# A change to a kernel

A Trainium2 kernel in raw Bass. Each change is traced through the code before it is run; then its result is given, and at the end why.

## The inputs

From the reference program:

~~~python
kernel_name = 'mk_gps_d2_gnn_r32_3c14df'
~~~

The reference program's inputs, by name, type and shape:

~~~text
x: float32 [3125, 256]
src: int32 [50000]
dst: int32 [50000]
L0_gnn_W: float32 [256, 256]
L0_gnn_att_src: float32 [256]
L0_gnn_att_dst: float32 [256]
L0_gnn_bias: float32 [256]
L0_gnn_W_ih: float32 [1024, 256]
L0_gnn_W_hh: float32 [1024, 256]
L0_mix_w_qkv: float32 [256, 768]
L0_mix_b_qkv: float32 [768]
L0_mix_kln_g: float32 [32]
L0_mix_kln_b: float32 [32]
L0_mix_vln_g: float32 [32]
L0_mix_vln_b: float32 [32]
L0_mix_w1: float32 [256, 256]
L0_mix_b1: float32 [256]
L0_mix_w2: float32 [256, 256]
L0_mix_b2: float32 [256]
L0_ffn_gate_w: float32 [256, 8]
L0_ffn_gate_b: float32 [8]
L0_ffn_W1: float32 [8, 256, 512]
L0_ffn_b1: float32 [8, 512]
L0_ffn_W2: float32 [8, 512, 256]
L0_ffn_b2: float32 [8, 256]
L1_gnn_W: float32 [256, 256]
L1_gnn_attn_l: float32 [8, 32]
L1_gnn_attn_r: float32 [8, 32]
L1_mix_Wqkv: float32 [256, 768]
L1_mix_Wproj: float32 [256, 256]
L1_mix_bproj: float32 [256]
L1_mix_ln_g: float32 [256]
L1_mix_ln_b: float32 [256]
L1_mix_Wg1: float32 [256, 64]
L1_mix_bg1: float32 [64]
L1_mix_Wg2: float32 [64, 256]
L1_mix_bg2: float32 [256]
L1_ffn_Wg: float32 [256, 8]
L1_ffn_bg: float32 [8]
L1_ffn_W1: float32 [8, 256, 512]
L1_ffn_b1: float32 [8, 512]
L1_ffn_W2: float32 [8, 512, 256]
L1_ffn_b2: float32 [8, 256]
~~~

## The kernel

This version passes the check below. Parts that the changes do not touch are left out, as marked.

~~~python
from contextlib import ExitStack
import concourse.bass as bass
from concourse import mybir
F32 = mybir.dt.float32
I32 = mybir.dt.int32
ALU = mybir.AluOpType
ACT = mybir.ActivationFunctionType
AX = mybir.AxisListType
MAX = bass.bass_isa.ReduceOp.max
N, E = 3125, 50000
P, NT = 125, 25
D = 256
KD = D // 128
HEADS, HC = 8, 32
NE, HID = 8, 512
KH = HID // 128
EPS = 1e-5
SLOPE = 0.2
# ... lines 19 to 23 left out
WIN = 2
GE = WIN * 128
NG = (E + NT * (GE - 1)) // GE + 1
# ... lines 27 to 33 left out
        self.eng, self.sem, self.per = eng, sem, per
# ... lines 35 to 47 left out
    def sem(self, name):
        self.sems.append(self.nc.alloc_semaphore(name))
        return self.sems[-1]
# ... lines 51 to 61 left out
def valid(t):
    return not isinstance(t, int) or 0 <= t < NT
def pipelined(eng, body, lag, slots=2):
# ... lines 65 to 75 left out
def row_of(t3, t):
    return t3[:, bass.ds(t, 1), :].rearrange("p a d -> p (a d)")
# ... lines 78 to 105 left out
def edge_tables(nc, m, src, dst, x, jobs):
    with Stage(nc) as c:
        def sb(n, s, d=F32):
            return c.enter_context(nc.sbuf_tensor(n, s, d))
        def sem(n):
            return c.sem(n)
# ... lines 112 to 131 left out
        loaded, chain, counted, summed = sem("edge_loaded"), sem("edge_chain"), sem("edge_counted"), sem("edge_summed")
        joined, stored, setup, tabled, turned = sem("edge_joined"), sem("edge_stored"), sem("edge_setup"), sem("edge_tabled"), sem("edge_turned")
# ... lines 134 to 136 left out
        with nc.Block() as block:
# ... lines 138 to 212 left out
            def _(pe):
# ... lines 214 to 217 left out
                for h in range(2):
                    for x in range(2):
                        at = (h * 2 + x) * 128
# ... lines 221 to 223 left out
def order_edges(nc, m, c, unordered, pairs, dstf, first):
    def sb(n, s, d=F32):
        return c.enter_context(nc.sbuf_tensor("order_" + n, s, d))
# ... lines 227 to 234 left out
    low_set, chain, owned, ranked, placed, moved, gone, go = [
        c.sem("order_" + n) for n in ("low_set", "chain", "owned", "ranked", "placed", "moved", "gone", "go")]
    def flags(eng):
        _, r = nc.values_load_multi_w_load_instructions(unordered[0:1, 0:2], engines=[eng.engine], min_val=0, max_val=P)
# ... lines 239 to 308 left out
    def sb(n, s):
        return c.enter_context(nc.sbuf_tensor(n, s, F32))
# ... lines 311 to 352 left out
def weights0_turned(nc, m):
    wn, an, gn = m.wn, m.an, m.gn
    with Stage(nc) as c2:
        mean = c2.enter_context(nc.sbuf_tensor("w0_mean", [128, 2 * HEADS], F32))
        turned, kept, chain = [c2.sem("w0_" + n) for n in ("turned", "kept", "chain")]
        with nc.Block() as block:
            @block.tensor
            def _(pe):
# ... lines 361 to 367 left out
                for k in range(KD):
                    for u in range(6):
                        at = 2 + 2 * k + u // 4
# ... lines 371 to 388 left out
def load_edges(nc, m, eng, edges_in, lo, hi):
    S = len(edges_in)
    def load(b, first):
        _, e0 = nc.values_load_multi_w_load_instructions(m.gtab[0:1, 1, bass.ds(b * S, S)], engines=[eng.engine],
                                                         min_val=0, max_val=E)
# ... lines 394 to 403 left out
def edge_columns(nc, m):
    with Stage(nc) as c, nc.sbuf_tensor("edge_tiles", [1, NG], F32) as tiles, nc.Block() as block:
        copied, spread, chain = c.sem("edge_tiles_copied"), c.sem("edge_tiles_spread"), c.sem("edge_local_chain")
# ... lines 407 to 420 left out
class GateHidden:
    def __init__(self, nc, m, c):
        def sb(n, s):
            return c.enter_context(nc.sbuf_tensor("gate_" + n, s, F32))
# ... lines 425 to 428 left out
        (self.chain, self.varred, self.powered, self.rows3, self.turned, self.scaled, self.made, self.bent) = [
            c.sem("gate_" + n) for n in ("chain", "varred", "powered", "rows3", "turned", "scaled", "made", "bent")]
# ... lines 431 to 442 left out
    def vector(self, v, t, s):
        m = self.m
        if valid(t):
            wait_count(v, self.turned, t - 1)
            v.tensor_scalar(self.x3[:, s, :], row_of(m.xs, t), self.scale3[:, bass.ds(t, 1)], self.shift3[:, bass.ds(t, 1)],
                            ALU.mult, ALU.add).then_inc(self.rows3, 1)
        if valid(t - 1):
            v.wait_ge(self.turned, t)
# ... lines 451 to 455 left out
    def tensor(self, pe, t, s):
        m = self.m
        if valid(t):
# ... lines 459 to 462 left out
            ins.then_inc(self.turned, 1)
# ... lines 464 to 474 left out
def node_tables(nc, m, tag, H, with_gate=False, edge_part=None):
    W = D + 2 * H
    C = 5
    with Stage(nc) as c:
        def sb(n, s):
            return c.enter_context(nc.sbuf_tensor(tag + n, s, F32))
        def sem(n):
            return c.sem(tag + n)
# ... lines 483 to 485 left out
        chain, normed, added, turned, staged, rowed, row_kept, ones_set, stored = [
            sem(n) for n in ("_chain", "_normed", "_added", "_turned", "_staged", "_rowed", "_row_kept", "_ones_set", "_stored")]
        edges_in = [sem(f"_edges_in{s}") for s in range(8)] if edge_part else []
        gate = GateHidden(nc, m, c) if with_gate else None
        with nc.Block() as block:
# ... lines 491 to 495 left out
            def _(v):
                if with_gate:
                    gate.vector_start(v)
                v.scalar_tensor_tensor(shift[:, :], m.mean[:, :], -1.0, m.rstd[:, :], ALU.mult, ALU.mult).then_inc(chain, 1)
                v.wait_ge(chain, 1)
                if H == 1:
                    v.memset(m.acc[:, :, D + 1:D + 2], 1.0).then_inc(ones_set, 1)
                def body(t, s):
                    if valid(t):
                        wait_count(v, turned, t - 1)
                        v.tensor_scalar(xn[:, s, :], row_of(m.xs, t), m.rstd[:, bass.ds(t, 1)], shift[:, bass.ds(t, 1)],
                                        ALU.mult, ALU.add).then_inc(normed, 1)
                    if valid(t - 3):
                        v.wait_ge(rowed, t - 2)
                        v.tensor_copy(row_of(m.adm[:, :, 0:H], t - 3), m.bank[3 - s][0:P, D + H:W])
                        v.tensor_copy(row_of(m.acc[:, :, 0:D + H], t - 3), m.bank[3 - s][0:P, 0:D + H]).then_inc(row_kept, 1)
                    if valid(t) and not with_gate:
                        v.wait_ge(normed, t + 1)
                        x_t = row_of(m.xs, t)
                        v.tensor_tensor(x_t, x_t, xn[:, s, :], ALU.add).then_inc(added, 1)
# ... lines 516 to 519 left out
            def _(a):
                def body(t, s):
                    if valid(t):
                        a.wait_ge(turned, t + 1)
                        wait_count(a, rowed, t - 1)
                        a.activation(xst[:, s, :, :], by_feature(m.bank[s]), ACT.Copy)
                        a.activation(m.xT[:, :, tile_cols(t)], by_feature(m.bank[s]), ACT.Copy).then_inc(staged, 1)
                    if with_gate:
                        gate.scalar(a, t, s)
                pipelined(a, body, 3 if with_gate else 0)
            @block.tensor
            def _(pe):
                def body(t, s):
                    if valid(t):
                        pe.wait_ge(normed, t + 1)
                        wait_count(pe, staged, t - 1)
                        for k in range(KD):
                            ins = pe.transpose(m.bank[s][:, k * 128:k * 128 + P], xn[:, s, k * 128:(k + 1) * 128], m.ident[0:P, 0:P])
                        ins.then_inc(turned, 1)
                    if valid(t - 2):
                        pe.wait_ge(staged, t - 1)
# ... lines 541 to 548 left out
            def _(sp):
# ... lines 550 to 553 left out
                for i in range(0, NT, C):
                    sp.wait_ge(row_kept, i + C)
                    sp.dma_start(m.table[H].rearrange("(t p) w -> p t w", p=P)[:, i:i + C, :],
                                 m.acc[:, i:i + C, 0:table_width(H)]).then_inc(stored, 16)
                sp.wait_ge(stored, 16 * (NT // C))
def score_bounds(nc, m, tag, H):
    with Stage(nc) as c:
        def sb(n, s, d=F32):
            return c.enter_context(nc.sbuf_tensor(tag + n, s, d))
        def sem(n):
            return c.sem(tag + n)
# ... lines 565 to 571 left out
        chain, ended, maxed, zed, exped = [sem(n) for n in ("_chain", "_ended", "_maxed", "_zed", "_exped")]
# ... lines 573 to 596 left out
        with nc.Block() as block:
            @block.vector
            def _(v):
                if H == 1:
                    k = Chain(v, zed, 0)
                    k.link(v.tensor_tensor(z[:, :, :], asrc, adm_a, ALU.add))
                    k.link(v.tensor_scalar(es[:, :, :], z[:, :, :], SLOPE, None, ALU.mult))
                    k.link(v.tensor_tensor(z[:, :, :], z[:, :, :], es[:, :, :], ALU.max))
                    v.tensor_tensor(z[:, :, :], z[:, :, :], adm_m, ALU.subtract).then_inc(zed, 1)
                    v.wait_ge(exped, 1)
                    with v.Fori(0, NT // 5) as b:
                        for u in range(5):
                            row = row_of(m.acc[:, :, 0:D + 2], b * 5 + u)
                            v.tensor_scalar(row, row, row_of(es, b * 5 + u), None, ALU.mult)
                else:
                    v.memset(m.acc[:, :, :], 0.0)
            @block.scalar
            def _(a):
                if H == 1:
                    a.wait_ge(zed, 4)
                    a.activation(es[:, :, :], z[:, :, :], ACT.Exp).then_inc(exped, 1)
def own_maxima(nc, m, c, tag, H, far):
    def sb(n, s, d=F32):
        return c.enter_context(nc.sbuf_tensor(tag + "_own" + n, s, d))
    def sem(n):
        return c.sem(tag + "_own" + n)
    idx = sb("_idx", [128, WIN], I32)
    rows = sb("_rows", [128, WIN, table_width(H)])
    one = sb("_one", [128, WIN, P])
    push = sb("_push", [P, WIN * 128])
    wide = sb("_wide", [128, WIN, P])
    cand = sb("_cand", [P, WIN * 128])
# ... lines 629 to 631 left out
    chain, hot, turned, fetched, widened, spread, bound, go = [
        sem(n) for n in ("_chain", "_hot", "_turned", "_fetched", "_widened", "_spread", "_bound", "_go")]
    adm_a, adm_m = m.adm[:, :, 0:H], m.adm[:, :, H:2 * H]
    def flag(eng):
        _, r = nc.values_load_multi_w_load_instructions(far[0:1, 0:1], engines=[eng.engine], min_val=0, max_val=1)
        return r[0]
    with nc.Block() as block:
        @block.gpsimd
        def _(pool):
            with pool.If(flag(pool) > 0):
                with pool.Fori(0, NG) as g:
                    pool.wait_ge(hot, g + 1)
                    pool.sem_inc(go, 1)
                    for w in range(WIN):
                        pool.indirect_dma_start(rows[:, w, :], None, m.table[H],
                                                bass.IndirectOffsetOnAxis(ap=idx[:, w:w + 1], axis=0)).then_inc(fetched, 16)
        @block.tensor
        def _(pe):
            with pe.If(flag(pe) > 0):
                with pe.Fori(0, NG) as g:
                    pe.wait_ge(hot, g + 1)
                    for w in range(WIN):
                        ins = pe.transpose(m.bank[0][0:P, w * 128:(w + 1) * 128], one[:, w, :], m.ident[:, :])
                    ins.then_inc(turned, 1)
                    for h in range(H):
                        pe.wait_ge(widened, g * H + (h + 1))
                        for w in range(WIN):
                            ins = pe.matmul(m.bank[1][0:P, w * 128:(w + 1) * 128], wide[:, w, :], m.ident[:, :], start=True, stop=True)
                        ins.then_inc(spread, 1)
        @block.vector
        def _(v):
            with v.If(flag(v) > 0):
                k = Chain(v, chain, 1)
                k.step(0)
                if H == 1:
                    k.link(v.tensor_copy(best[:, :, :], m.acc[:, :, D:D + 1]))
                else:
                    k.link(v.memset(best[:, :, :], -FLOOR))
                k = Chain(v, chain, 1 + WIN + 1 + H * (WIN + 3))
                with v.Fori(0, NG) as g:
                    k.step(g)
                    k.base = k.base + 1
                    _, tile = nc.values_load_multi_w_load_instructions(m.gtab[0:1, 0, bass.ds(g, 1)], engines=[v.engine],
                                                                       min_val=0, max_val=NT - 1)
                    k.link(v.tensor_copy(idx[:, :], m.eall[:, bass.ds(g * 4, 4)].rearrange("p (w x) -> p w x", x=2)[:, :, 0]))
                    for w in range(WIN):
                        k.link(v.tensor_scalar(one[:, w, :], m.count[:, :], m.local[:, bass.ds(g * WIN + w, 1)], None, ALU.is_equal))
                    v.sem_inc(hot, 1)
                    v.wait_ge(turned, g + 1)
                    k.link(v.tensor_scalar(push[:, :], m.bank[0][0:P, 0:WIN * 128], -1.0, FLOOR, ALU.add, ALU.mult))
                    v.wait_ge(fetched, g * (16 * WIN) + 16 * WIN)
                    for h in range(H):
                        for w in range(WIN):
                            k.link(v.tensor_scalar(wide[:, w, :], m.ones[:, 0:P], rows[:, w, D + h:D + h + 1], None, ALU.mult))
                        v.sem_inc(widened, 1)
                        v.wait_ge(spread, g * H + (h + 1))
                        k.link(v.tensor_tensor(cand[:, :], m.bank[1][0:P, 0:WIN * 128], push[:, :], ALU.add))
                        k.link(v.tensor_reduce(top[:, :], cand[:, :], AX.X, ALU.max))
                        mine = row_of(best[:, :, h:h + 1], tile[0])
                        k.link(v.tensor_tensor(mine, mine, top[:, :], ALU.max))
                    k.close()
                k = Chain(v, bound, 3)
                k.link(v.tensor_tensor(adm_m, adm_a, best[:, :, :], ALU.add))
# ... lines 695 to 713 stand in the diff
            wts = sb("_wts", [128, 2, PW, 1])
            won = sb("_won", [128, 2, PW, P])
        else:
            msg = sb("_msg", [128, 2, PW, D + H])
# ... lines 718 to 869 stand in the diff
        def sb(n, s):
            return c.enter_context(nc.sbuf_tensor("cell_" + n, s, F32))
        def sem(n):
            return c.sem("cell_" + n)
        rden = sb("rden", [P, NT])
        hb = sb("hb", [P, 2, D])
        hbT = sb("hbT", [128, 2, KD, P])
        gio = sb("gio", [P, 2, 2 * D])
        gg = sb("gg", [P, 2, D])
        cc = sb("cc", [P, 2, D])
        tc = sb("tc", [P, 2, D])
        inv, agged, tanhed, turned, kept, gated, acted = sem("inv"), sem("agged"), sem("tanhed"), sem("turned"), sem("kept"), sem("gated"), sem("acted")
        celled, ctanhed, hid, addd = sem("celled"), sem("ctanhed"), sem("hid"), sem("addd")
        with nc.Block() as block:
            @block.vector
            def _(v):
                v.reciprocal(rden[:, :], m.acc[:, :, D + 1]).then_inc(inv, 1)
                v.wait_ge(inv, 1)
                def body(t, s):
                    if valid(t - 5):
                        v.wait_ge(ctanhed, t - 4)
                        v.tensor_tensor(cc[:, 1 - s, :], gio[:, 1 - s, D:2 * D], tc[:, 1 - s, :], ALU.mult).then_inc(hid, 1)
                    if valid(t):
                        wait_count(v, turned, t - 1)
                        v.scalar_tensor_tensor(hb[:, s, :], row_of(m.acc[:, :, 0:D], t), rden[:, bass.ds(t, 1)], m.gbias[:, :],
                                               ALU.mult, ALU.add).then_inc(agged, 1)
                    if valid(t - 5):
                        v.wait_ge(hid, t - 4)
                        x = row_of(m.xs, t - 5)
                        v.tensor_tensor(x, x, cc[:, 1 - s, :], ALU.add).then_inc(addd, 1)
                    if valid(t - 6):
                        wait_count(v, addd, t - 5)
                        v.bn_stats(row_of(m.stats, t - 6), row_of(m.xs, t - 6))
                    if valid(t - 3):
                        v.wait_ge(acted, t - 2)
                        wait_count(v, addd, t - 4)
# ... lines 906 to 908 left out
            def _(a):
                def body(t, s):
# ... lines 911 to 918 left out
                    if valid(t - 1):
                        a.wait_ge(turned, t)
                        wait_count(a, gated, t - 2)
                        a.activation(hbT[:, 1 - s, :, :], by_feature(m.bank[1 - s]), ACT.Copy).then_inc(kept, 1)
# ... lines 923 to 927 left out
            def _(pe):
                def body(t, s):
                    if valid(t - 1):
                        pe.wait_ge(tanhed, t)
                        wait_count(pe, kept, t - 2)
                        for k in range(KD):
                            ins = pe.transpose(m.bank[1 - s][:, k * 128:k * 128 + P], hb[:, 1 - s, k * 128:(k + 1) * 128], m.ident[0:P, 0:P])
                        ins.then_inc(turned, 1)
                    if valid(t - 2):
                        pe.wait_ge(kept, t - 1)
# ... lines 938 to 944 left out
def mix0_keys(nc, m):
    G = 2 * HEADS
    with Stage(nc) as c:
        def sb(n, s):
            return c.enter_context(nc.sbuf_tensor("keys_" + n, s, F32))
        def sem(n):
            return c.sem("keys_" + n)
# ... lines 952 to 957 left out
        xstaged, made, biased, squared, reduced, varred, powered, normed, summed, zeroed = [
            sem(n) for n in ("staged", "made", "biased", "squared", "reduced", "varred", "powered", "normed", "summed", "zeroed")]
        norm_chain, kept = sem("norm_chain"), sem("kept")
        edges_in = [sem(f"edges_in{s}") for s in range(8)]
        with nc.Block() as block:
# ... lines 963 to 966 left out
            def _(a):
                def body(t, s):
                    if valid(t):
                        wait_count(a, made, t - 1)
                        a.activation(xst[:, s % 2, :, :], m.xT[:, :, tile_cols(t)], ACT.Copy).then_inc(xstaged, 1)
                    if valid(t - 1):
                        a.wait_ge(biased, t)
                        wait_count(a, reduced, t - 2)
                        a.activation(sq[:, (s - 1) % 2, :], kv[:, (s - 1) % 4, :], ACT.Square).then_inc(squared, 1)
                pipelined(a, body, 1, 4)
            @block.tensor
            def _(pe):
                pe.wait_ge(zeroed, 1)
                pe.matmul(m.bank[2][:, 0:D], zeros[:, :], zeros[:, :].unsqueeze(1).to_broadcast([P, KD, 128]), start=True, stop=False)
                def body(t, s):
                    if valid(t):
                        pe.wait_ge(xstaged, t + 1)
                        wait_count(pe, biased, t - 1)
                        for k in range(KD):
                            ins = pe.matmul(m.bank[s % 2][0:P, :], xst[:, s % 2, k, :], m.wkv[:, k, :], start=(k == 0), stop=(k == KD - 1))
                        ins.then_inc(made, 1)
                    if valid(t - 4):
                        o = s
                        pe.wait_ge(normed, t - 3)
                        for k in range(KD):
                            ins = pe.matmul(m.bank[2][:, k * 128:(k + 1) * 128], kv[:, o, k * 128:(k + 1) * 128],
                                            kv[:, o, D + k * 128:D + (k + 1) * 128], start=False, stop=False, skip_group_check=True)
                        ins.then_inc(summed, 1)
                pipelined(pe, body, 4, 4)
                pe.matmul(m.bank[2][:, 0:D], zeros[:, :], zeros[:, :].unsqueeze(1).to_broadcast([P, KD, 128]),
                          start=False, stop=True).then_inc(summed, 1)
            @block.gpsimd
            def _(pool):
                def body(t, s):
                    pool.wait_ge(varred, t + 1)
                    wait_count(pool, norm_chain, (t - 2) * 2 + 1)
                    pool.tensor_tensor(rs[:, s, :], var[:, s, :], m.half[0:P, 0:G], ALU.pow).then_inc(powered, 1)
                pipelined(pool, body, 0)
            @block.vector
            def _(v):
# ... lines 1007 to 1009 left out
                def body(t, s):
# ... lines 1011 to 1015 left out
                    if valid(t - 3):
                        v.wait_ge(powered, t - 2)
                        v.tensor_tensor(grouped(kv[:, o3, :]), grouped(kv[:, o3, :]),
                                        rs[:, o3 % 2, :].unsqueeze(2).to_broadcast([P, G, HC]), ALU.mult).then_inc(norm_chain, 1)
# ... lines 1020 to 1025 left out
                    if valid(t):
                        v.wait_ge(made, t + 1)
                        wait_count(v, summed, t - 3)
# ... lines 1029 to 1033 left out
                v.wait_ge(summed, NT + 1)
                v.tensor_scalar(m.kv[:, :, :].rearrange("p k n -> p (k n)"), m.bank[2][:, 0:D], 1.0 / N, None, ALU.mult).then_inc(kept, 1)
                v.wait_ge(kept, 1)
                v.tensor_tensor(m.kv[:, :, :], m.kv[:, :, :], m.headmask[:, :].unsqueeze(1).to_broadcast([128, KD, 128]), ALU.mult)
def mix0_queries(nc, m):
    with Stage(nc) as c:
        def sb(n, s):
            return c.enter_context(nc.sbuf_tensor("query_" + n, s, F32))
        def sem(n):
            return c.sem("query_" + n)
# ... lines 1044 to 1047 left out
        with nc.Block() as block:
# ... lines 1049 to 1077 left out
            def _(a):
                def body(t, s):
                    if valid(t):
                        a.wait_ge(queried, t + 1)
                        wait_count(a, mixed, t - 1)
                        for k in range(KD):
                            ins = a.activation(qT[:, s, k, :], m.bank[s][:, k * 128:k * 128 + P], ACT.Identity, bias=m.bq[:, k:k + 1])
                        ins.then_inc(qkept, 1)
                    if valid(t - 2):
                        a.wait_ge(hidden, t - 1)
                        a.activation(m.xT[:, :, tile_cols(t - 2)], by_feature(m.bank[4 + s]), ACT.Copy).then_inc(hkept, 1)
# ... lines 1089 to 1091 left out
                def body(t, s):
                    v.wait_ge(mixed, t + 1)
                    wait_count(v, hidden, t - 1)
                    v.tensor_tensor(ret[:, s, :, :], by_feature(m.bank[2 + s]), m.xT[:, :, tile_cols(t)], ALU.add).then_inc(returned, 1)
                pipelined(v, body, 0)
def mix0_out(nc, m):
    with Stage(nc) as c:
        def sb(n, s):
            return c.enter_context(nc.sbuf_tensor("mixout_" + n, s, F32))
        def sem(n):
            return c.sem("mixout_" + n)
        hT = sb("hT", [128, 2, KD, P])
        bent, made, biased, added = [sem(n) for n in ("bent", "made", "biased", "added")]
        edges_in = [sem(f"edges_in{s}") for s in range(8)]
        with nc.Block() as block:
# ... lines 1107 to 1111 left out
                def body(t, s):
                    wait_count(a, made, t - 1)
                    for k in range(KD):
                        ins = a.activation(hT[:, s, k, :], m.xT[:, k, tile_cols(t)], ACT.Gelu, bias=m.b1[:, k:k + 1])
                    ins.then_inc(bent, 1)
                pipelined(a, body, 0)
            @block.tensor
            def _(pe):
                def body(t, s):
                    pe.wait_ge(bent, t + 1)
                    wait_count(pe, added, t - 1)
                    for k in range(KD):
                        ins = pe.matmul(m.bank[s][0:P, 0:D], hT[:, s, k, :], m.w2[:, k, :], start=(k == 0), stop=(k == KD - 1))
                    ins.then_inc(made, 1)
# ... lines 1126 to 1128 left out
                def body(t, s):
                    x = row_of(m.xs, t)
                    v.tensor_tensor(x, x, m.b2[:, :], ALU.add).then_inc(biased, 1)
                    v.wait_ge(biased, t + 1)
                    v.wait_ge(made, t + 1)
                    v.tensor_tensor(x, x, m.bank[s][0:P, 0:D], ALU.add).then_inc(added, 1)
                pipelined(v, body, 0)
def experts(nc, m, tag, gw, gb, W1, b1, W2, b2, weighted, jobs, out):
    B, C = 5, 5
# ... lines 1138 to 1140 left out
    with Stage(nc) as c:
        def sb(n, s, d=F32):
            return c.enter_context(nc.sbuf_tensor(tag + n, s, d))
        def sem(n):
            return c.sem(tag + n)
# ... lines 1146 to 1156 left out
        one = [sb(f"_one{i}", [P, NT, NE]) for i in range(2)]
        both = sb("_both", [P, NT, NE])
# ... lines 1159 to 1165 left out
        count = sb("_count", [128, NE])
# ... lines 1167 to 1200 left out
        def halves(u, x):
            at = (u % 2 * 2 + x) * C
# ... lines 1203 to 1205 left out
        chain, numbered, normed, turned, staged, logged, kept = [
            sem(n) for n in ("_chain", "_numbered", "_normed", "_turned", "_staged", "_logged", "_kept")]
        masked, ranked, tabled, hot, hot_read, inverted, indexed, chosen, exped = [
# ... lines 1209 to 1214 left out
        flipped, flat, hidden, bent, made, summed, halved, used = [
# ... lines 1216 to 1223 left out
        with nc.Block() as block:
# ... lines 1225 to 1293 left out
            def _(pe):
# ... lines 1295 to 1297 left out
                def turn(t):
                    pe.wait_ge(normed, t + 1)
                    if t >= 2:
                        pe.wait_ge(staged, t - 1)
                    for k in range(KD):
                        ins = pe.transpose(m.bank[t % 2][:, k * 128:k * 128 + P], m.acc[:, t, k * 128:(k + 1) * 128], m.ident[0:P, 0:P])
                    ins.then_inc(turned, 1)
# ... lines 1305 to 1311 left out
                def rank(i):
                    pe.wait_ge(masked, i + 1)
                    at = both[:, i * B:(i + 1) * B, :].rearrange("p t e -> p (t e)")
# ... lines 1315 to 1392 left out
            def _(v):
# ... lines 1394 to 1399 left out
                def keep(t):
                    v.wait_ge(logged, t + 1)
                    v.tensor_tensor(row_of(lg, t), m.bank[2 + t % 2][0:P, 0:NE], gbs[:, :], ALU.add).then_inc(kept, 1)
# ... lines 1403 to 1467 left out
                for g in range(NC // C):
                    s = g % 2
                    at = slice(g * C, (g + 1) * C)
# ... lines 1471 to 1530 left out
    def sb(n, s):
        return c.enter_context(nc.sbuf_tensor(n, s, F32))
# ... lines 1533 to 1557 left out
def score_columns1(nc, m):
    al = m.al
    with Stage(nc) as c2:
        pr = c2.enter_context(nc.sbuf_tensor("w1_prod", [128, KD, 2, D], F32))
        chain = c2.sem("w1_chain")
        with nc.Block() as block:
            @block.vector
            def _(v):
                k = Chain(v, chain, 0)
                for b in range(KD):
                    for x in range(2):
                        k.link(v.tensor_tensor(pr[:, b, x, :], m.nodew[:, b, 0:D], al[:, x, :], ALU.mult))
                        at = D + x * HEADS
                        k.link(v.tensor_reduce(m.nodew[:, b, at:at + HEADS], pr[:, b, x, :].rearrange("p (h c) -> p h c", c=HC), AX.X, ALU.add))
def mix1_keys(nc, m):
    C = 5
    with Stage(nc) as c:
        def sb(n, s):
            return c.enter_context(nc.sbuf_tensor("keys1_" + n, s, F32))
        def sem(n):
            return c.sem("keys1_" + n)
        rden = sb("rden", [P, NT, HEADS])
        neg = sb("neg", [P, 2, C, D])
        made, kept, topped, chain, lowered, exped = [sem(n) for n in ("made", "kept", "topped", "chain", "lowered", "exped")]
# ... lines 1582 to 1584 left out
                def body(t, s):
                    wait_count(pe, kept, t - 4)
                    for o in range(KD):
                        for k in range(KD):
                            ins = pe.matmul(m.bank[s][:, o * 128:o * 128 + P], m.wqkv[:, k, D + o * 128:D + (o + 1) * 128],
                                            m.xT[:, k, tile_cols(t)], start=(k == 0), stop=(k == KD - 1))
                    ins.then_inc(made, 1)
# ... lines 1592 to 1622 left out
def mix1_context(nc, m):
    with Stage(nc) as c:
        def sb(n, s):
            return c.enter_context(nc.sbuf_tensor("ctx_" + n, s, F32))
        def sem(n):
            return c.sem("ctx_" + n)
# ... lines 1629 to 1635 left out
        staged, exped, turned, made, ekept, vkept, summed, zeroed, chain = [
            sem(n) for n in ("staged", "exped", "turned", "made", "ekept", "vkept", "summed", "zeroed", "chain")]
        bias_chain, added = sem("bias_chain"), sem("added")
# ... lines 1639 to 1641 left out
                def body(t, s):
                    wait_count(a, turned, t - 1)
                    for k in range(KD):
                        ins = a.activation(ekT[:, s, k, :], m.kT[:, k, tile_cols(t)], ACT.Exp, bias=m.nmax[:, k:k + 1],
                                           accum_out=part[:, k, bass.ds(t, 1)])
                    ins.then_inc(exped, 1)
                    wait_count(a, made, t - 1)
                    a.activation(xst[:, s, :, :], m.xT[:, :, tile_cols(t)], ACT.Copy).then_inc(staged, 1)
# ... lines 1650 to 1678 left out
                def body(t, s):
                    x = row_of(m.xs, t)
                    v.scalar_tensor_tensor(x, x, -1.0, m.bproj[:, :], ALU.add, ALU.add).then_inc(bias_chain, 1)
                    v.wait_ge(turned, t + 1)
                    wait_count(v, summed, t - 1)
                    v.tensor_copy(ek[:, s, :], m.bank[s][0:P, 0:D]).then_inc(ekept, 1)
                    v.wait_ge(made, t + 1)
                    v.tensor_copy(vv[:, s, :], m.bank[2 + s][0:P, 0:D]).then_inc(vkept, 1)
                    v.wait_ge(bias_chain, t + 1)
                    x = row_of(m.xs, t)
                    v.tensor_tensor(x, x, row_of(m.acc[:, :, 0:D], t), ALU.add).then_inc(added, 1)
# ... lines 1690 to 1698 left out
def mix1_out(nc, m):
    with Stage(nc) as c:
        def sb(n, s):
            return c.enter_context(nc.sbuf_tensor("out1_" + n, s, F32))
        def sem(n):
            return c.sem("out1_" + n)
# ... lines 1705 to 1707 left out
        queried, qkept, mixed, gated, opened, gone, made, added = [
# ... lines 1709 to 1740 left out
                def body(t, s):
                    a.wait_ge(queried, t + 1)
                    wait_count(a, mixed, t - 1)
                    a.activation(qT[:, s, :, :], by_feature(m.bank[s]), ACT.Copy).then_inc(qkept, 1)
                    a.wait_ge(gated, t + 1)
                    wait_count(a, gone, t - 1)
                    for k in range(KD):
                        ins = a.activation(eg[:, s, k, :], m.bank[6][:, k * 128:k * 128 + P], ACT.Sigmoid, bias=m.bg2[:, k:k + 1])
                    ins.then_inc(opened, 1)
# ... lines 1750 to 1752 left out
                def body(t, s):
                    if valid(t):
                        v.wait_ge(opened, t + 1)
                        v.wait_ge(mixed, t + 1)
                        wait_count(v, made, t - 1)
                        v.tensor_tensor(goT[:, s, :, :], by_feature(m.bank[2 + s]), eg[:, s, :, :], ALU.mult).then_inc(gone, 1)
                    if valid(t - 1):
                        x = row_of(m.xs, t - 1)
                        v.wait_ge(made, t)
                        v.tensor_tensor(x, x, m.bank[5 - s][0:P, 0:D], ALU.add).then_inc(added, 1)
                    if valid(t - 2):
                        v.wait_ge(added, t - 1)
                        v.bn_stats(row_of(m.stats, t - 2), row_of(m.xs, t - 2))
                pipelined(v, body, 2)
def program(nc, w, out):
    m = Memory()
    m.edges = nc.dram_tensor("edge_list", [E + PAD, 2], I32).ap()
    m.table = {H: nc.dram_tensor(f"table{H}", [N, table_width(H)], F32).ap() for H in (1, HEADS)}
# ... lines 1771 to 1774 left out
        def sb(n, s, d=F32):
            return c.enter_context(nc.sbuf_tensor(n, s, d))
        m.bank = [c.enter_context(nc.psum_tensor(f"bank{i}", [128, 512], F32)) for i in range(8)]
        m.ident = sb("ident", [128, 128])
        m.ones = sb("ones", [128, 128])
        m.before = sb("before", [P, P])
        m.headmask = sb("headmask", [128, 128])
        m.count = sb("count", [128, P])
        m.local = sb("local", [128, NG * WIN])
# ... lines 1784 to 1786 left out
        m.acc = sb("acc", [P, NT, D + HEADS])
        m.adm = sb("adm", [P, NT, 2 * HEADS])
# ... lines 1789 to 1793 left out
        m.gtab = sb("gtab", [1, 2, NG], I32)
# ... lines 1795 to 1797 left out
        m.eall = sb("eall", [128, NG * 4], I32)
# ... lines 1799 to 1849 left out
~~~

## The check

Each version is built for the chip and then run in the instruction-level simulator with its race detector on. The run must end, and the outputs must be finite and agree with the reference within bounds. A version can fail by a data race, a semaphore race, a deadlock, NaN or inf, wrong values, a read of memory that it has not written, or a refusal by the build. The simulator fills memory that was never written with NaN and refuses most reads of bytes that still belong to an earlier tile.

## Change 1, to the kernel above

~~~diff
--- before.py
+++ after.py
@@ -695,19 +695,18 @@
                 k.link(v.tensor_scalar(low[:, :, :], adm_m, SLOPE, None, ALU.mult))
                 k.link(v.tensor_tensor(adm_m, adm_m, low[:, :, :], ALU.max))
 def edge_sums(nc, m, tag, H):
-    T, R = 8, 8
+    R, O = 8, 4
     W = table_width(H)
     PW = 2 * WIN
     NP = NG // 2
-    NR = NP // T
+    LOAD = 4
     with Stage(nc) as c:
         def sb(n, s, d=F32):
             return c.enter_context(nc.sbuf_tensor(tag + n, s, d))
         def sem(n):
             return c.sem(tag + n)
-        idx = sb("_idx", [128, R, PW], I32)
         rows = sb("_rows", [128, R, PW, W])
-        one = sb("_one", [128, T, PW, P])
+        one = sb("_one", [128, O, PW, P])
         oneT = sb("_oneT", [P, 2, PW * 128])
         stage = sb("_stage", [P, 4, 2, 2 * H])
         if H == 1:
@@ -718,152 +717,148 @@
         z = sb("_z", [128, 2, PW, H])
         y = sb("_y", [128, 2, PW, H])
         gathered = [sem(f"_gathered{r}") for r in range(R)]
-        staged, turned, kept, scored, zed, exped = sem("_staged"), sem("_turned"), sem("_kept"), sem("_scored"), sem("_zed"), sem("_exped")
-        numbered = sem("_numbered")
-        msged, summed, added, chain, go = sem("_msged"), sem("_summed"), sem("_added"), sem("_chain"), sem("_go")
-        turn_banks = (m.bank[0], m.bank[7])
+        marked, turned, kept, scored, zchain, zed, exped, weighed, summed, added = [
+            sem(n) for n in ("_marked", "_turned", "_kept", "_scored", "_zchain", "_zed", "_exped", "_weighed", "_summed", "_added")]
+        turn_bank = m.bank[0]
         sum_banks = [m.bank[2:4], m.bank[4:6]]
         scores_of = [m.bank[i][:, 0:PW * 2 * H].rearrange("p (w x) -> p w x", w=PW) for i in (1, 6)]
         def valid(q):
-            return not isinstance(q, int) or 0 <= q < NP
-        def wait(eng, sem, value):
-            if not isinstance(value, int) or value > 0:
-                eng.wait_ge(sem, value)
-        def rounds(eng, body):
-            for u in range(T):
-                body(0, u)
-            with eng.Fori(1, NR - 1) as b:
-                for u in range(T):
-                    body(b, u)
-            for u in range(T):
-                body(NR - 1, u)
-            for u in range(4):
-                body(NR, u)
-        def tiles_of(eng, g, n):
-            _, tiles = nc.values_load_multi_w_load_instructions(m.gtab[0:1, 0, bass.ds(g, n)], engines=[eng.engine],
-                                                                min_val=0, max_val=NT - 1)
-            return tiles
+            return 0 <= q < NP
+        def tiles_of(eng):
+            held = []
+            def of(q):
+                if q % LOAD == 0:
+                    _, held[:] = nc.values_load_multi_w_load_instructions(
+                        m.gtab[0:1, 0, q * 2:(q + LOAD) * 2], engines=[eng.engine], min_val=0, max_val=NT - 1,
+                        skip_runtime_bounds_check_because="the table's entries are cut to the last tile")
+                return held[q % LOAD * 2:q % LOAD * 2 + 2]
+            return of
         with nc.Block() as block:
             @block.gpsimd
             def _(pool):
-                def body(b, r):
-                    q = b * T + r
-                    pool.wait_ge(numbered, q + 1)
-                    wait(pool, summed if H == 1 else msged, q - (R - 1))
-                    pool.sem_inc(go, 1)
+                for q in range(NP):
+                    if q >= R:
+                        pool.wait_ge(summed if H == 1 else weighed, q - R + 1)
                     for w in range(PW):
-                        pool.indirect_dma_start(rows[:, r % R, w, :], None, m.table[H],
-                                                bass.IndirectOffsetOnAxis(ap=idx[:, r % R, w:w + 1], axis=0)).then_inc(gathered[r % R], 16)
-                for r in range(T):
-                    body(0, r)
-                with pool.Fori(1, NR) as b:
-                    for r in range(T):
-                        body(b, r)
+                        at = (q * PW + w) * 2
+                        pool.indirect_dma_start(rows[:, q % R, w, :], None, m.table[H],
+                                                bass.IndirectOffsetOnAxis(ap=m.eall[:, at:at + 1], axis=0)).then_inc(gathered[q % R], 16)
             @block.tensor
             def _(pe):
-                def body(b, u):
-                    q = b * T + u
-                    if valid(q):
-                        pe.wait_ge(staged, q + 1)
-                        wait(pe, kept, q - 1)
-                        for w in range(PW):
-                            ins = pe.transpose(turn_banks[u % 2][0:P, w * 128:(w + 1) * 128], one[:, u, w, :], m.ident[:, :])
-                        ins.then_inc(turned, 1)
-                    if valid(q - 1):
-                        u1 = (u - 1) % T
+                def keep_going(n):
+                    for _ in range(n):
+                        pe.matmul(m.bank[7][:, 0:128], m.ident[:, :], m.ident[:, :], start=True, stop=True)
+                def sums(q):
+                    pe.wait_ge(weighed, q + 1)
+                    if q >= 2:
+                        pe.wait_ge(added, 2 * q - 2)
+                    for w in range(PW):
+                        left, right = (won[:, q % 2, w, :], rows[:, q % R, w, :]) if H == 1 else (one[:, q % O, w, :], msg[:, q % 2, w, :])
+                        ins = pe.matmul(sum_banks[q % 2][w // WIN][0:P, 0:W], left, right,
+                                        start=(w % WIN == 0), stop=(w % WIN == WIN - 1))
+                    ins.then_inc(summed, 1)
+                def scores(q):
+                    pe.wait_ge(kept, q + 1)
+                    if q >= 2:
+                        pe.wait_ge(zed, q - 1)
+                    for w in range(PW):
+                        ins = pe.matmul(scores_of[q % 2][:, w, :], oneT[:, q % 2, w * 128:(w + 1) * 128],
+                                        stage[:, q % 4, w // WIN, :], start=True, stop=True)
+                    ins.then_inc(scored, 1)
+                def turn(q):
+                    pe.wait_ge(marked, q + 1)
+                    if q >= 1:
                         pe.wait_ge(kept, q)
-                        wait(pe, zed, q - 2)
-                        for w in range(PW):
-                            ins = pe.matmul(scores_of[u1 % 2][:, w, :], oneT[:, u1 % 2, w * 128:(w + 1) * 128],
-                                            stage[:, u1 % 4, w // WIN, :], start=True, stop=True)
-                        ins.then_inc(scored, 1)
-                    q3, u3 = q - 3, (u - 3) % T
-                    if valid(q3):
-                        pe.wait_ge(msged, q3 + 1)
-                        wait(pe, added, q3 * 2 - 2)
-                        for w in range(PW):
-                            left, right = (won[:, u3 % 2, w, :], rows[:, u3 % R, w, :]) if H == 1 else (one[:, u3, w, :], msg[:, u3 % 2, w, :])
-                            ins = pe.matmul(sum_banks[u3 % 2][w // WIN][0:P, 0:W], left, right,
-                                            start=(w % WIN == 0), stop=(w % WIN == WIN - 1))
-                        ins.then_inc(summed, 1)
-                rounds(pe, body)
+                    for w in range(PW):
+                        ins = pe.transpose(turn_bank[0:P, w * 128:(w + 1) * 128], one[:, q % O, w, :], m.ident[:, :])
+                    ins.then_inc(turned, 1)
+                for i in range(NP + 3):
+                    keep_going(2)
+                    if valid(i - 3):
+                        sums(i - 3)
+                    keep_going(2)
+                    if valid(i - 1):
+                        scores(i - 1)
+                    keep_going(2)
+                    if valid(i):
+                        turn(i)
             @block.scalar
             def _(a):
-                def body(b, u):
-                    q = b * T + u
-                    q3, u3 = q - 3, (u - 3) % T
-                    if valid(q3):
-                        a.wait_ge(zed, q3 + 1)
-                        a.activation(wts[:, u3 % 2, :, :] if H == 1 else msg[:, u3 % 2, :, D:D + H], z[:, u3 % 2, :, :],
-                                     ACT.Exp).then_inc(exped, 1)
-                    if valid(q):
-                        tiles = tiles_of(a, q * 2, 2)
-                        wait(a, scored, q - 1)
-                        for i in range(2):
-                            a.activation(stage[:, u % 4, i, :], row_of(m.adm[:, :, 0:2 * H], tiles[i]), ACT.Copy)
-                        a.wait_ge(turned, q + 1)
-                        a.activation(oneT[:, u % 2, :], turn_banks[u % 2][0:P, 0:PW * 128], ACT.Copy).then_inc(kept, 1)
-                rounds(a, body)
+                tiles_at = tiles_of(a)
+                def expose(q):
+                    a.wait_ge(zed, q + 1)
+                    if H == 1:
+                        if q >= 2:
+                            a.wait_ge(weighed, q - 1)
+                        a.activation(wts[:, q % 2, :, :], z[:, q % 2, :, :], ACT.Exp).then_inc(exped, 1)
+                    else:
+                        if q >= 2:
+                            a.wait_ge(summed, q - 1)
+                        a.activation(msg[:, q % 2, :, D:D + H], z[:, q % 2, :, :], ACT.Exp).then_inc(exped, 1)
+                def keep(q):
+                    tiles = tiles_at(q)
+                    if q >= 4:
+                        a.wait_ge(scored, q - 3)
+                    for i in range(2):
+                        a.activation(stage[:, q % 4, i, :], row_of(m.adm[:, :, 0:2 * H], tiles[i]), ACT.Copy)
+                    a.wait_ge(turned, q + 1)
+                    if q >= 2:
+                        a.wait_ge(scored, q - 1)
+                    a.activation(oneT[:, q % 2, :], turn_bank[0:P, 0:PW * 128], ACT.Copy).then_inc(kept, 1)
+                for i in range(NP + 2):
+                    if valid(i - 2):
+                        expose(i - 2)
+                    if valid(i):
+                        keep(i)
             @block.vector
             def _(v):
-                def number(q, u):
-                    v.tensor_copy(idx[:, u, :], m.eall[:, bass.ds(q * 8, 8)].rearrange("p (w x) -> p w x", x=2)[:, :, 0]).then_inc(numbered, 1)
-                def add(q, u, i):
-                    wait(v, added, q * 2 + i)
-                    acc = row_of(m.acc[:, :, 0:W], tiles[2 * (u % 4) + i])
-                    v.tensor_tensor(acc, acc, sum_banks[u % 2][i][0:P, 0:W], ALU.add).then_inc(added, 1)
-                for q in range(R - 3):
-                    number(q, q)
-                tiles = []
-                def body(b, u):
-                    q = b * T + u
-                    q3, u3 = q - 3, (u - 3) % T
-                    q4, q5 = q - 4, q - 5
-                    turn = q3 // R if isinstance(q3, int) else b * (T // R) + (u - 3) // R
-                    zq, yq = z[:, u3 % 2, :, :], y[:, u3 % 2, :, :]
-                    if valid(q3):
-                        v.wait_ge(scored, q3 + 1)
-                        v.wait_ge(gathered[u3 % R], turn * (16 * PW) + 16 * PW)
-                    if valid(q5):
-                        v.wait_ge(summed, q5 + 1)
-                    for w in range(PW):
-                        if valid(q3) and w == 0:
-                            v.tensor_tensor(zq, rows[:, u3 % R, :, D:D + H], scores_of[u3 % 2][:, :, 0:H], ALU.add).then_inc(chain, 1)
-                        if valid(q3) and w == 1:
-                            v.wait_ge(chain, q3 * 3 + 1)
-                            v.scalar_tensor_tensor(yq, zq, SLOPE, zq, ALU.mult, ALU.max).then_inc(chain, 1)
-                        if valid(q3) and w == 2:
-                            v.wait_ge(chain, q3 * 3 + 2)
-                            v.tensor_tensor(zq, yq, scores_of[u3 % 2][:, :, H:2 * H], ALU.subtract).then_inc(chain, 1)
-                        if valid(q3) and w == 3:
-                            v.wait_ge(chain, q3 * 3 + 3)
-                            v.tensor_scalar(zq, zq, 0.0, None, ALU.min).then_inc(zed, 1)
-                        if valid(q):
-                            ins = v.tensor_scalar(one[:, u, w, :], m.count[:, :], m.local[:, bass.ds(q * PW + w, 1)], None, ALU.is_equal)
-                            if w == PW - 1:
-                                ins.then_inc(staged, 1)
-                    if valid(q + R - 3):
-                        number(q + R - 3, u3 % R)
-                    if valid(q3) and H == 1:
-                        v.wait_ge(exped, q3 + 1)
-                        for w in range(PW):
-                            ins = v.tensor_scalar(won[:, u3 % 2, w, :], m.count[:, :], m.local[:, bass.ds(q3 * PW + w, 1)],
-                                                  wts[:, u3 % 2, w, :], ALU.is_equal, ALU.mult)
-                        ins.then_inc(msged, 1)
-                    if valid(q3) and H > 1:
-                        v.wait_ge(exped, q3 + 1)
-                        for w in range(PW):
-                            ins = v.tensor_tensor(msg[:, u3 % 2, w, 0:D].rearrange("p (h x) -> p h x", h=H),
-                                                  rows[:, u3 % R, w, 0:D].rearrange("p (h x) -> p h x", h=H),
-                                                  msg[:, u3 % 2, w, D:D + H].unsqueeze(2).to_broadcast([128, H, D // H]), ALU.mult)
-                        ins.then_inc(msged, 1)
+                tiles_at = tiles_of(v)
+                def add(q, i, tile):
+                    if 2 * q + i > 0:
+                        v.wait_ge(added, 2 * q + i)
+                    acc = row_of(m.acc[:, :, 0:W], tile)
+                    v.tensor_tensor(acc, acc, sum_banks[q % 2][i][0:P, 0:W], ALU.add).then_inc(added, 1)
+                def mark(q):
+                    there = m.local[:, q * PW:(q + 1) * PW].unsqueeze(2).to_broadcast([128, PW, P])
+                    v.tensor_tensor(one[:, q % O, :, :], m.count[:, :].unsqueeze(1).to_broadcast([128, PW, P]), there,
+                                    ALU.is_equal).then_inc(marked, 1)
+                def weigh(q):
+                    v.wait_ge(exped, q + 1)
+                    if H == 1:
+                        if q >= 2:
+                            v.wait_ge(summed, q - 1)
+                        v.tensor_tensor(won[:, q % 2, :, :], one[:, q % O, :, :], wts[:, q % 2, :, :].to_broadcast([128, PW, P]),
+                                        ALU.mult).then_inc(weighed, 1)
+                    else:
+                        v.tensor_tensor(msg[:, q % 2, :, 0:D].rearrange("p w (h x) -> p w h x", h=H),
+                                        rows[:, q % R, :, 0:D].rearrange("p w (h x) -> p w h x", h=H),
+                                        msg[:, q % 2, :, D:D + H].unsqueeze(3).to_broadcast([128, PW, H, D // H]),
+                                        ALU.mult).then_inc(weighed, 1)
+                for i in range(NP + 4):
+                    q, q2, q4 = i, i - 2, i - 4
+                    zq, yq = z[:, q2 % 2, :, :], y[:, q2 % 2, :, :]
+                    got = scores_of[q2 % 2]
                     if valid(q4):
-                        if u % 4 == 0:
-                            tiles[:] = tiles_of(v, q4 * 2, 8)
+                        tiles = tiles_at(q4)
                         v.wait_ge(summed, q4 + 1)
-                        add(q4, u, 0)
-                        add(q4, u, 1)
-                rounds(v, body)
+                        add(q4, 0, tiles[0])
+                    if valid(q2):
+                        v.wait_ge(gathered[q2 % R], (q2 // R + 1) * (16 * PW))
+                        v.wait_ge(scored, q2 + 1)
+                        v.tensor_tensor(zq, rows[:, q2 % R, :, D:D + H], got[:, :, 0:H], ALU.add).then_inc(zchain, 1)
+                    if valid(q4):
+                        add(q4, 1, tiles[1])
+                    if valid(q2):
+                        v.wait_ge(zchain, 3 * q2 + 1)
+                        v.scalar_tensor_tensor(yq, zq, SLOPE, zq, ALU.mult, ALU.max).then_inc(zchain, 1)
+                        v.wait_ge(zchain, 3 * q2 + 2)
+                        v.tensor_tensor(zq, yq, got[:, :, H:2 * H], ALU.subtract).then_inc(zchain, 1)
+                        v.wait_ge(zchain, 3 * q2 + 3)
+                        v.tensor_scalar(zq, zq, 0.0, None, ALU.min).then_inc(zed, 1)
+                    if valid(q):
+                        mark(q)
+                    if valid(q2):
+                        weigh(q2)
                 v.wait_ge(added, 2 * NP)
 def graph_attention0(nc, m):
     with Stage(nc) as c:
~~~

### Trace

1. The diff, in order, all inside `edge_sums`.
- `T, R = 8, 8` becomes `R, O = 8, 4`; `NR` goes; `LOAD = 4` is new.
- `idx` goes; `one` shrinks to 4 slots.
- Semaphores: `staged` becomes `marked`, `msged` becomes `weighed`, `chain` becomes `zchain`; `numbered` and `go` go. One `turn_bank = m.bank[0]` replaces two.
- `rounds` goes, and every loop is unrolled. `tiles_of` loads 8 `gtab` entries once per 4 trips.
- GpSimd gathers with offsets read straight from `m.eall`.
- TensorE: `keep_going` writes bank 7; the order is `sums(i-3)`, `scores(i-1)`, `turn(i)`.
- ScalarE: `expose(i-2)`, `keep(i)`.
- VectorE: `add(i-4)`, the z chain at `i-2`, `mark(i)`, `weigh(i-2)`, with broadcast operands.

2. Counts. GE = 256, and NG = (50000 + 25·255)//256 + 1 = 220 + 1 = 221. This gives NP = 110 and PW = 4. The old code had NR = 110//8 = 13, so it produced pairs 0..103 in the main rounds and 104..107 in the tail `body(NR, u)`. Its gathers stopped at 103, yet it ended on `v.wait_ge(added, 2 * NP)` = 220. That count cannot be reached by a passing kernel, so the passing version ran with another NG, one with NP a multiple of 8. The lines after the NG assignment (27 to 33) are left out. The smallest fitting value is NG = 224, NP = 112. With NP = 112 the last load is q = 108, `gtab[0:1, 0, 216:224]`, inside NG. The last offset column is (111·4+3)·2 = 894 < 896.

3. Offsets. The old `number` copied `eall[q*8 + 2w]` into `idx`. The new `at = (q*PW + w)*2` is the same column, int32, in SBUF. `m.eall` is filled in earlier stages, where the old VectorE copy read it without a wait, and nothing in this block writes it. The `numbered` wait leaves together with `idx`.

4. `rows`, 8 slots. Gather q waits for `summed` or `weighed` >= q-7, which marks pair q-8 done. For H = 1, `sums(q-8)` is the last reader, and it follows `weigh(q-8)`, which follows the z chain through `zed` and `exped`. For H = 8, `weigh(q-8)` is the last reader. `gathered[q%8]` is awaited at (q2//8+1)·64: 64 for q2 = 0, 128 for q2 = 8. Can the increments of gather 8 meet the wait for 64? Gather 8 is held until `weighed`/`summed` reaches 1, which comes after VectorE passed that wait. The increments cannot meet it. The removed `pool.sem_inc(go, 1)` had no waiter.

5. `one`, 4 slots. `mark(q)` overwrites the slot of q-4, and `mark` has no wait of its own. Its readers are `turn(q-4)`, `weigh(q-4)` (H = 1) and `sums(q-4)` (H = 8). In the same iteration, before the mark, VectorE runs `v.wait_ge(summed, q4 + 1)`, with q4 = q-4. At q = 4, `summed` >= 1 means `sums(0)` is complete. That follows `weighed` >= 1, `exped`, `zed`, `scored`, `kept` and `turned` for pair 0. All three readers are covered. `weigh(q)` reading `one` after `mark(q)` on the same engine is ordered through `marked`, `turned`, `kept`, `scored`, `zed`, `exped`.

6. Bank 0, now single. `turn(q)` waits `kept >= q`, so the ScalarE copy of q-1 is complete. `keep(q)` waits `turned >= q+1`. The write and the read alternate. Four transposes fill 4·128 = 512 fp32 columns, one bank.

7. Bank 7. The `keep_going` matmuls are TensorE only, with `start=True, stop=True`, and nothing in this block reads bank 7. The Trainium skill, "PSUM — Partial Sum Buffer", states that matmuls start and complete in program order and that a first matmul clears bits in its own bank only. These full-array writes have no row tiles and touch bank 7 only; banks 2 to 5 keep their groups. The old code also overwrote bank 7 here, so no live data is lost.

8. `oneT`, `stage` and score banks 1 and 6. `oneT[q%2]` waits `scored >= q-1` and `stage[q%4]` waits `scored >= q-3`. `scores(q)` waits `kept >= q+1`, an increment on the last ScalarE instruction of `keep`, after the `stage` copies, the same shape as before. `scores(q)` waits `zed >= q-1`, the end of the chain q-2 that read that bank. VectorE reads after `scored >= q2+1`. At i = 5, VectorE reads bank 6 (q2 = 3) while `scores(4)` writes bank 1, so the banks differ.

9. `z` and `y`. The chain for q2 overwrites `z[q2%2]`, last read by `expose(q2-2)`. `weigh(q2-2)` waited `exped >= q2-1` two iterations earlier on VectorE. `zchain` gains 3 per pair: 1, 2, 3 for pair 0, and 331..333 for pair 110. The `y` read of q2-2 is covered by the `zchain` waits since then.

10. `wts`, `won`, `msg`. For H = 1, `expose(q)` waits `weighed >= q-1` and `weigh(q)` waits `summed >= q-1`. For H = 8, `weigh` has no `summed` wait: does it overwrite `msg[q%2, :, 0:D]` under `sums(q-2)`? `expose(q)` waits `summed >= q-1`, and `weigh(q)` waits `exped >= q+1`, which carries that order.

11. Sum banks and `acc`. `sums(q)` waits `added >= 2q-2`, both adds of q-2. The adds chain on `added >= 2q+i`, so two groups of one tile are ordered. `held` is refilled only at q%4 = 0, when all 8 earlier entries are used. The final count is 2·NP.

12. Deadlock. VectorE iteration i needs `sums(i-4)` and `scores(i-2)`, both in TensorE iteration i-1. Those need `weigh(i-4)` (VectorE i-2), the adds of i-6 (VectorE i-2), `keep(i-2)` and `zed` of i-4. `turn(i-1)` needs `mark(i-1)`. `weigh(i-2)` needs `expose(i-2)` in ScalarE iteration i, behind `keep(i-1)`, which needs `turn(i-1)`; of VectorE that needs nothing later than i-1. `expose(i-2)` for H = 8 needs `sums(i-4)`, already seen. `sums(i-3)` precedes `turn(i)` and needs `weigh(i-3)` from VectorE i-1. No cycle forms. Loop ends NP+3, NP+2 and NP+4 reach pair NP-1 in every stage.

13. Values and operands. `one·wts` equals the old `is_equal` times `wts`. The inputs of `mark` and `weigh` are SBUF and start at partition 0. The H = 8 `weigh` has three free dims, [4, 8, 32]. Each PSUM read is the only PSUM input. SBUF use shrinks. Register use over 28 unrolled loads of 8 values, and the new keyword, rest on the builder; the Trainium skill does not say.

14. Weighing. No race, cycle or wrong index appears in the printed lines. The riskiest access is `mark(q)` overwriting the 4-slot `one`, closed by `v.wait_ge(summed, q4 + 1)`. Remaining risks are a build refusal over registers or the keyword, and the last `gtab` slice if NG were really 221. The forecast is a pass.

Verdict before the run: it passes the check (chance of passing: 66 in 100).

### Result

The version passed the check. It also gave the right result on a Trainium2 chip.

## Why change 1 passed

A near version failed with a data race:

~~~text
PsumBankConflict: PSUM bank conflict (core 0): DVE READ(bank1) and the earlier PE WRITE(bank1) both use PSUM bank 1, partitions 0-31, and nothing orders them: the earlier instruction is PE instruction #557 and engine DVE is only synchronized with PE instructions through #547.
Prior Instruction I-5056 :  PE Matmult out=[dt.float32@bank1_set+128:[[512, 128], [1, 128]]] in=[dt.float32@ident_set:[[128, 128], [1, 128]], dt.float32@ident_set:[[128, 128], [1, 128]]] start_tensor_calc=True stop_tensor_calc=True tile_size=(128, 128) tile_position=(0, 0) 
[cut]
~~~

From that version to this one:

~~~diff
--- before.py
+++ after.py
@@ -720,5 +720,5 @@
         marked, turned, kept, scored, zchain, zed, exped, weighed, summed, added = [
             sem(n) for n in ("_marked", "_turned", "_kept", "_scored", "_zchain", "_zed", "_exped", "_weighed", "_summed", "_added")]
-        turn_banks = (m.bank[0], m.bank[7])
+        turn_bank = m.bank[0]
         sum_banks = [m.bank[2:4], m.bank[4:6]]
         scores_of = [m.bank[i][:, 0:PW * 2 * H].rearrange("p (w x) -> p w x", w=PW) for i in (1, 6)]
@@ -748,5 +748,5 @@
                 def keep_going(n):
                     for _ in range(n):
-                        pe.matmul(m.bank[1][:, 128:256], m.ident[:, :], m.ident[:, :], start=True, stop=True)
+                        pe.matmul(m.bank[7][:, 0:128], m.ident[:, :], m.ident[:, :], start=True, stop=True)
                 def sums(q):
                     pe.wait_ge(weighed, q + 1)
@@ -768,8 +768,8 @@
                 def turn(q):
                     pe.wait_ge(marked, q + 1)
-                    if q >= 2:
-                        pe.wait_ge(kept, q - 1)
+                    if q >= 1:
+                        pe.wait_ge(kept, q)
                     for w in range(PW):
-                        ins = pe.transpose(turn_banks[q % 2][0:P, w * 128:(w + 1) * 128], one[:, q % O, w, :], m.ident[:, :])
+                        ins = pe.transpose(turn_bank[0:P, w * 128:(w + 1) * 128], one[:, q % O, w, :], m.ident[:, :])
                     ins.then_inc(turned, 1)
                 for i in range(NP + 3):
@@ -805,5 +805,5 @@
                     if q >= 2:
                         a.wait_ge(scored, q - 1)
-                    a.activation(oneT[:, q % 2, :], turn_banks[q % 2][0:P, 0:PW * 128], ACT.Copy).then_inc(kept, 1)
+                    a.activation(oneT[:, q % 2, :], turn_bank[0:P, 0:PW * 128], ACT.Copy).then_inc(kept, 1)
                 for i in range(NP + 2):
                     if valid(i - 2):
~~~

The weakest place is the filler `keep_going`: TensorE matmuls issued six times per trip with no wait and no increment. The Trainium skill, "PSUM — Partial Sum Buffer", states that two engines on one bank and quadrant collide even at different columns. An unsynchronised write to all four quadrants, like this filler's over 128 partitions, therefore needs a bank that no other engine touches in the block.

`pe.matmul(m.bank[7][:, 0:128], ...)` gives it one: nothing reads bank 7 here. The near version wrote `m.bank[1][:, 128:256]`, beside the scores, which take at most 4·2·8 = 64 columns of bank 1. Its message names that pair of accesses: I-5056, a matmul of `ident_set` by `ident_set` into `bank1_set+128`, against a DVE read of bank 1. The read is likely the `got[:, :, 0:H]` add, which waits on `scored` and so covers only matmuls up to `scores(q2)`, not fillers issued afterwards. The columns are disjoint and the bank is shared, so message and skill page agree.

Freeing bank 7 leaves one `turn_bank`. The wait was tightened to match: `pe.wait_ge(kept, q)` holds `turn(q)` until the ScalarE copy of q-1 out of bank 0 is complete. No run of bank 0 alone with `kept >= q - 1` is shown.

The trace in hindsight. The forecast was right. Steps 6 and 7 decided it: bank 0 alternates under `kept >= q`, and bank 7 has no reader.

Step 9 is true in "waited `exped >= q2-1` two iterations earlier", but its example "331..333 for pair 110" exists only if NP exceeds 110. Step 2's NG = 224, NP = 112 is an inference resting on left-out lines 27 to 33; the printed formula gives 221 and 110, and no run shows the value. Step 13 used that guess in its 28 loads and left the registers and the new keyword to the builder; step 3 rests on left-out lines for the filling of `m.eall`.

The pass settles the doubts on registers, the new keyword and the last `gtab` slice.

To carry over. When filler matmuls without semaphores are added to keep TensorE busy, check that the PSUM bank and quadrants they write are read or written by no other engine in that block, whatever the columns, unless the accesses are ordered. When two alternating banks are merged to free one, check that the writer's engine has waited for the immediately preceding reader.
